# A change to a kernel

A Trainium2 kernel in raw Bass. Each change is traced through the code before it is run; then its result is given, and at the end why.

## The inputs

From the reference program:

~~~python
kernel_name = 'mk_conv_seq_d2_conv_nchw128_r4_f4dc82'
~~~

The reference program's inputs, by name, type and shape:

~~~text
x: float32 [32, 32, 16, 16]
L0_conv_ln1_w: float32 [32]
L0_conv_ln2_w: float32 [32]
L0_conv_dw_w: float32 [16, 1, 3, 3]
L0_conv_dw_b: float32 [16]
L0_conv_qkvl_w: float32 [32, 16, 1, 1]
L0_conv_qkvl_b: float32 [32]
L0_conv_fc1_w: float32 [128, 32, 1, 1]
L0_conv_fc1_b: float32 [128]
L0_conv_pos_w: float32 [128, 1, 3, 3]
L0_conv_pos_b: float32 [128]
L0_conv_fc2_w: float32 [32, 128, 1, 1]
L0_conv_fc2_b: float32 [32]
L1_conv_Wq: float32 [32, 32]
L1_conv_bq: float32 [32]
L1_conv_Wk: float32 [32, 32]
L1_conv_bk: float32 [32]
L1_conv_Wv: float32 [32, 32]
L1_conv_bv: float32 [32]
~~~

## The kernel

This version passes the check below. Parts that the changes do not touch are left out, as marked.

~~~python
from contextlib import ExitStack
import concourse.bass as bass
from concourse import mybir
ALU = mybir.AluOpType
ACT = mybir.ActivationFunctionType
F32 = mybir.dt.float32
AX_X = mybir.AxisListType.X
P = 128
C = 32
G = P // C
B = 32
SIDE = 16
NPIX = SIDE * SIDE
HALVES = 2
SLOTS = B // G
CHUNKS = SLOTS // 2
BANK = 512
C2, C4 = C // 2, C // 4
HID = 128
ROW = SIDE + 1
ROWS = SIDE + 2
IMAGE = ROWS * ROW
INNER = ROW + 1
CLASSES = 4
POOLED = NPIX // 4
QK = 2 * G * C4
LN_EPS = 1e-5
PROBS = 2
TAPS = [(dy, dx) for dy in (-1, 0, 1) for dx in (-1, 0, 1)]
CENTRE = 4
TAP_ORDER = [4, 0, 1, 2, 3, 5, 6, 7, 8]
LOW = (0, 1, 2, 3)
HIGH = (4, 5, 6, 7)
def columns(sizes):
    at, out = 0, {}
    for name, n in sizes:
        out[name] = (at, at + n)
        at += n
    return out, at
FIRST_COLS, FIRST_N = columns([("centre", C), ("mean", C), ("ln1_w", 1), ("ln2_w", 1)])
SECOND_COLS, SECOND_N = columns([
# ... lines 42 to 44 left out
THIRD_COLS, THIRD_N = columns([
    ("fc1_w", HID), ("fc1_b", 1), ("taps", 9 * C), ("pos_b", G), ("fc2_w", C), ("fc2_rot", G * C),
    ("fc2_b", 1), ("wq", C), ("wk", C), ("wv", P), ("bq", 1), ("bk", 1), ("bv", P),
])
def quadrant(q):
    return slice(C * q, C * (q + 1))
def rotated(g, t):
    return (g + t) % G
def build(nc, x_in, first_in, second_in, third_in, out):
    with ExitStack() as ctx:
        def sb(name, shape):
            return ctx.enter_context(nc.sbuf_tensor(name, shape, F32))
        def sem(name):
            return ctx.enter_context(nc.semaphore(name))
        ps = ctx.enter_context(nc.psum_tensor("ps", [P, 8, BANK], F32))
# ... lines 60 to 65 left out
        hpad = sb("hpad", [P, (SLOTS * G + 1) * IMAGE])
        parity = sb("parity", [P, CHUNKS, CLASSES * P])
        swapped = sb("swapped", [P, CHUNKS, BANK])
        rstd = sb("rstd", [P, CHUNKS, BANK])
# ... lines 70 to 78 left out
        res1 = sb("res1", [P, CHUNKS, BANK])
        m = sb("m", [P, CHUNKS, BANK])
        acc = sb("acc", [P, 2 * G, BANK])
        X = sb("X", [P, CHUNKS, BANK])
        v_tok = sb("v_tok", [P, SLOTS, 2 * P])
        prob = sb("prob", [P, PROBS * G, 2 * NPIX])
        smax = sb("smax", [P, SLOTS, 2 * G])
        row_sum = sb("row_sum", [P, SLOTS, 2 * G])
        row_inv = sb("row_inv", [P, SLOTS, 2 * G])
        def c1(name):
            return first[:, FIRST_COLS[name][0]:FIRST_COLS[name][1]]
        def c2(name):
            return second[:, SECOND_COLS[name][0]:SECOND_COLS[name][1]]
        def c3(name):
            return third[:, THIRD_COLS[name][0]:THIRD_COLS[name][1]]
        def slot(buf, s):
            return buf[:, s // 2, (s % 2) * NPIX:(s % 2 + 1) * NPIX]
        def slots(ap):
            return ap.rearrange("p (t n) -> p t n", n=NPIX)
        def in_rows(ap):
            return ap.rearrange("p (y s) -> p y s", s=SIDE)
        def padded(buf, first, n, tap):
            dy, dx = TAPS[tap]
            off = first * IMAGE + INNER + dy * ROW + dx
            return buf[:, off:off + n * IMAGE].rearrange("p (i y s) -> p i y s", i=n, s=ROW)[:, :, 0:SIDE, 0:SIDE]
        def h_first(k, g):
            return (G * k + g) * 2
        def two(banks):
            lo, hi = banks
            return ps[:, lo:hi + 1:hi - lo, :]
        def pair(banks, k):
            return two(banks[2 * (k % 2):2 * (k % 2) + 2])[:, :, 0:NPIX]
        def acc_buf(k, g):
            return acc[:, G * (k % 2) + g, :]
        x_loaded = [sem(f"x_loaded{k}") for k in range(CHUNKS)]
# ... lines 114 to 125 left out
        attn_conv, attn_gelu, mixed, res1_ready = (
            sem("attn_conv"), sem("attn_gelu"), sem("mixed"), sem("res1_ready"))
        fc1_done, hid_gelu, conv_done, conv_gelu, fc2_done, X_ready = (
            sem("fc1_done"), sem("hid_gelu"), sem("conv_done"), sem("conv_gelu"), sem("fc2_done"), sem("X_ready"))
        q_proj, k_proj, q_ready, k_ready, v_proj, v_ready = (
            sem("q_proj"), sem("k_proj"), sem("q_ready"), sem("k_ready"), sem("v_proj"), sem("v_ready"))
        scores_done, max_ready, exp_done, v_scaled, av_done, y_ready, stored = (
            sem("scores_done"), sem("max_ready"), sem("exp_done"), sem("v_scaled"), sem("av_done"),
            sem("y_ready"), sem("stored"))
        dve_chain = sem("dve_chain")
        block = ctx.enter_context(nc.Block())
        @block.sync
        def _(sp):
            def load(k):
                sp.dma_start(x[:, k, :], x_in[:, k * BANK:(k + 1) * BANK]).then_inc(x_loaded[k], 16)
            load(0)
            load(1)
            sp.dma_start(second[:, :], second_in).then_inc(second_loaded, 16)
            load(2)
            load(3)
            sp.dma_start(third[:, :], third_in).then_inc(third_loaded, 16)
            for k in range(CHUNKS):
                sp.wait_ge(y_ready, 2 * k + 2)
                sp.dma_start(out[:, k * BANK:(k + 1) * BANK], m[:, k, :]).then_inc(stored, 16)
            sp.wait_ge(stored, 16 * CHUNKS)
        @block.gpsimd
        def _(pool):
            def zero_border(buf, n, zeroed):
                rows = buf[:, 0:n * IMAGE].rearrange("p (i y s) -> p i y s", i=n, s=ROW)
                below = buf[:, IMAGE - ROW:IMAGE - ROW + n * IMAGE].rearrange("p (i c) -> p i c", i=n)
                pool.memset(buf[:, 0:ROW], 0.0).then_inc(zeroed, 1)
                pool.memset(below[:, :, 0:2 * ROW], 0.0).then_inc(zeroed, 1)
                pool.memset(rows[:, :, 1:SIDE + 1, 0:1], 0.0).then_inc(zeroed, 1)
            pool.memset(eps_col[:, :], LN_EPS).then_inc(eps_set, 1)
            zero_border(npad, SLOTS, attn_border_zeroed)
            pool.memset(kf[:, :, :], 0.0).then_inc(kf_zeroed, 1)
            pool.memset(att_blocks[:, :, :], 0.0).then_inc(blocks_zeroed, 1)
            pool.wait_ge(second_loaded, 16)
            pool.tensor_copy(mix_w[:, :, :], c2("keep").unsqueeze(1).to_broadcast([P, SLOTS, C])
                             ).then_inc(mix_preset, 1)
            zero_border(hpad, SLOTS * G, mlp_border_zeroed)
        @block.tensor
        def _(pe):
            def centre(ln, k, banks):
                for t in range(2):
                    s = 2 * k + t
                    for g in range(G):
                        last = pe.matmul(ps[quadrant(rotated(g, s)), banks[s % 4], 0:NPIX], c1("centre")[quadrant(g), :],
                                         slot((x, res1)[ln], s)[quadrant(g), :], start=True, stop=True)
                last.then_inc(centred[ln], 1)
            def variance(ln, k, banks):
                pe.wait_ge(squared[ln], k + 1)
                for t in range(2):
                    s = 2 * k + t
                    for g in range(G):
                        q = rotated(g, s)
                        last = pe.matmul(ps[quadrant(g), banks[s % 4], 0:NPIX], c1("mean")[quadrant(q), :],
                                         slot(swapped, s)[quadrant(q), :], start=True, stop=True)
                last.then_inc(var_ready[ln], 1)
            def qk(H, bank):
                for a in range(2):
                    k = 2 * H + a
                    pe.wait_ge(parity_split, CLASSES * (k + 1))
                    for cl in range(CLASSES):
                        at = (a * CLASSES + cl) * QK
                        last = pe.matmul(ps[:, bank, at:at + QK], parity[:, k, cl * P:(cl + 1) * P],
                                         c2("qk_w"), start=True, stop=True)
                last.then_inc(qk_proj, 1)
            def attn_conv_taps(H, lo, hi, banks):
                for i in range(lo, hi):
                    tap = TAP_ORDER[i]
                    for t in range(G):
                        s = G * H + t
                        for g in range(G):
                            last = pe.matmul(ps[quadrant(rotated(g, s)), banks[t], 0:NPIX],
                                             c2("attn_taps")[quadrant(g), tap * C:(tap + 1) * C],
                                             padded(npad[quadrant(g), :], s, 1, tap),
                                             start=i == 0, stop=i == 8)
                if hi == 9:
                    last.then_inc(attn_conv, 1)
            def pool_queries(H, bank):
                pe.wait_ge(qk_gelu, H + 1)
                q_cols = qk_tok[:, H, :].rearrange("p (a k w d) -> p a k w d", a=2, k=CLASSES, w=2)
                for cl in range(CLASSES):
                    last = pe.matmul(ps[:, bank, 0:QK], c2("pool")[:, cl * P:(cl + 1) * P],
                                     q_cols[:, :, cl, 0, :], start=cl == 0, stop=cl == CLASSES - 1)
                last.then_inc(q_pooled, 1)
            def channel_scores(H, banks):
                pe.wait_ge(k_pooled, H + 1)
                pe.wait_ge(q_scaled, H + 1)
                for half in range(2):
                    rows = slice(POOLED * half, POOLED * (half + 1))
                    for a in range(2):
                        for g in range(G):
                            q = rotated(g, 2 * a + half)
                            last = pe.matmul(ps[quadrant(q), banks[half], a * C4:(a + 1) * C4],
                                             kf[rows, 2 * H + a, quadrant(g)],
                                             qf[rows, 2 * H + a, g * C4:(g + 1) * C4], start=True, stop=True)
                last.then_inc(att_scores, 1)
            def turn(H, bank):
                pe.wait_ge(att_placed, H + 1)
                for t in range(G):
                    for q in range(G):
                        last = pe.matmul(ps[quadrant(q), bank, t * C4:(t + 1) * C4],
                                         att_blocks[quadrant(q), H, t * C:(t + 1) * C],
                                         c2("ident")[quadrant(q), :], start=True, stop=True)
                last.then_inc(att_turned, 1)
            def mix(H, banks):
                pe.wait_ge(mix_ready, H + 1)
                pe.wait_ge(attn_gelu, 2 * H + 2)
                for t in range(G):
                    s = G * H + t
                    for g in range(G):
                        q = rotated(g, s)
                        last = pe.matmul(ps[quadrant(g), banks[t], 0:NPIX], mix_w[quadrant(q), s, :],
                                         slot(swapped, s)[quadrant(q), :],
                                         start=True, stop=True)
                last.then_inc(mixed, 1)
            def fc1(k, g, bank):
                pe.matmul(ps[:, bank, :], c3("fc1_w")[quadrant(g), :], m[quadrant(g), k, :],
                          start=True, stop=True).then_inc(fc1_done, 1)
            def fc1_all(k, banks):
                pe.wait_ge(normed[1], k + 1)
                for g in range(G):
                    fc1(k, g, banks[g])
            def conv_taps(k, lo, hi, banks):
                for i in range(lo, hi):
                    tap = TAP_ORDER[i]
                    for g in range(G):
                        for r in range(G):
                            last = pe.matmul(ps[quadrant(rotated(r, g)), banks[g], :],
                                             c3("taps")[quadrant(r), tap * C:(tap + 1) * C],
                                             padded(hpad[quadrant(r), :], h_first(k, g), 2, tap), start=i == 0, stop=i == 8)
                if hi == 9:
                    last.then_inc(conv_done, 1)
            def fc2_hidden(k, bank):
                for g in range(G):
                    pe.matmul(ps[quadrant(g), bank, :], c3("fc2_w"), padded(hpad, h_first(k, g), 2, CENTRE),
                              start=True, stop=False)
            def fc2_conv(k, bank):
                for g in range(G):
                    pe.wait_ge(conv_gelu, G * k + g + 1)
                    last = pe.matmul(ps[quadrant(g), bank, :], c3("fc2_rot")[:, g * C:(g + 1) * C], acc_buf(k, g),
                                     start=False, stop=True)
                last.then_inc(fc2_done, 1)
            def project(w, k, banks):
                for t in range(2):
                    for g in range(G):
                        last = pe.matmul(ps[quadrant(rotated(g, 2 * k + t)), banks[t], 0:NPIX],
                                         c3(w)[quadrant(g), :], slot(X, 2 * k + t)[quadrant(g), :],
                                         start=True, stop=True)
                return last
            def queries(k, banks):
                pe.wait_ge(X_ready, k + 1)
                project("wq", k, banks).then_inc(q_proj, 1)
            def keys(k, banks):
                pe.wait_ge(q_ready, k + 1)
                project("wk", k, banks).then_inc(k_proj, 1)
            def values(k, bank):
                pe.wait_ge(X_ready, k + 1)
                for t in range(2):
                    for jt in range(2):
                        at = (2 * t + jt) * P
                        last = pe.matmul(ps[:, bank, at:at + P], X[:, k, at:at + P], c3("wv"), start=True, stop=True)
                last.then_inc(v_proj, 1)
            def scores(s, quadrants, banks):
                for jt in range(2):
                    for q in quadrants:
                        last = pe.matmul(ps[:, banks[q], jt * NPIX:(jt + 1) * NPIX],
                                         slot(swapped, s)[quadrant(q), jt * P:(jt + 1) * P],
                                         slot(rstd, s)[quadrant(q), :], start=True, stop=True)
                last.then_inc(scores_done, 1)
            def weighted_values(s, bank):
                pe.wait_ge(v_scaled, s + 1)
                for jt in range(2):
                    for g in range(G):
                        at = jt * P + g * C
                        last = pe.matmul(ps[quadrant(g), bank, 0:NPIX], v_tok[:, s, at:at + C],
                                         prob[:, G * (s % PROBS) + g, jt * NPIX:(jt + 1) * NPIX],
                                         start=jt == 0, stop=jt == 1)
                last.then_inc(av_done, 1)
            pe.wait_ge(first_loaded, 16)
            pe.wait_ge(x_loaded[0], 16)
            centre(0, 0, LOW)
            pe.wait_ge(x_loaded[1], 16)
# ... lines 311 to 355 left out
            pe.wait_ge(hid_gelu, 2)
            conv_taps(0, 0, 1, LOW)
            pe.wait_ge(attn_gelu, 4)
            fc1_all(1, HIGH)
            conv_taps(0, 1, 3, LOW)
            pe.wait_ge(hid_gelu, 4)
            mix(1, HIGH)
            conv_taps(0, 3, 4, LOW)
            pe.wait_ge(res1_ready, 3)
            centre(1, 2, HIGH)
            conv_taps(0, 4, 5, LOW)
            pe.wait_ge(res1_ready, 4)
            centre(1, 3, HIGH)
            conv_taps(0, 5, 6, LOW)
            variance(1, 2, HIGH)
            variance(1, 3, HIGH)
            conv_taps(0, 6, 9, LOW)
            pe.wait_ge(log_ready[1], 4)
            conv_taps(1, 0, 3, HIGH)
            pe.wait_ge(conv_gelu, 1)
            fc2_hidden(0, 0)
            pe.wait_ge(normed[1], 3)
            pe.wait_ge(conv_gelu, 4)
            fc1(2, 0, 2)
            fc1(2, 1, 3)
            fc2_conv(0, 0)
            conv_taps(1, 3, 4, HIGH)
            pe.wait_ge(hid_gelu, 5)
            fc1(2, 2, 2)
            fc1(2, 3, 3)
            queries(0, (0, 1))
            conv_taps(1, 4, 5, HIGH)
            pe.wait_ge(hid_gelu, 6)
            values(0, 3)
            keys(0, (0, 1))
            conv_taps(1, 5, 6, HIGH)
            pe.wait_ge(k_ready, 1)
            pe.wait_ge(v_ready, 1)
            scores(0, range(G), LOW)
            conv_taps(1, 6, 8, HIGH)
            pe.wait_ge(exp_done, 2)
            scores(1, (0, 1), LOW)
            conv_taps(1, 8, 9, HIGH)
            pe.wait_ge(exp_done, 4)
            scores(1, (2, 3), LOW)
            pe.wait_ge(exp_done, 5)
            weighted_values(0, 0)
            pe.wait_ge(exp_done, 8)
            pe.wait_ge(y_ready, 1)
            weighted_values(1, 0)
            pe.wait_ge(y_ready, 2)
            conv_taps(2, 0, 2, LOW)
            pe.wait_ge(conv_gelu, 5)
            fc2_hidden(1, 4)
            pe.wait_ge(normed[1], 4)
            pe.wait_ge(conv_gelu, 8)
            fc1(3, 0, 6)
            fc1(3, 1, 7)
            fc2_conv(1, 4)
            conv_taps(2, 2, 3, LOW)
            pe.wait_ge(hid_gelu, 7)
            fc1(3, 2, 6)
            fc1(3, 3, 7)
            queries(1, (4, 5))
            conv_taps(2, 3, 4, LOW)
            pe.wait_ge(hid_gelu, 8)
            values(1, 7)
            keys(1, (4, 5))
            conv_taps(2, 4, 5, LOW)
            pe.wait_ge(k_ready, 2)
            pe.wait_ge(v_ready, 2)
            scores(2, range(G), HIGH)
            conv_taps(2, 5, 7, LOW)
            pe.wait_ge(exp_done, 10)
            scores(3, (0, 1), HIGH)
            conv_taps(2, 7, 8, LOW)
            pe.wait_ge(exp_done, 12)
            scores(3, (2, 3), HIGH)
            conv_taps(2, 8, 9, LOW)
            pe.wait_ge(exp_done, 13)
            weighted_values(2, 4)
            pe.wait_ge(exp_done, 16)
            pe.wait_ge(y_ready, 3)
            weighted_values(3, 4)
            pe.wait_ge(y_ready, 4)
            conv_taps(3, 0, 2, HIGH)
            pe.wait_ge(conv_gelu, 9)
            fc2_hidden(2, 0)
            fc2_conv(2, 0)
            conv_taps(3, 2, 3, HIGH)
            queries(2, (0, 1))
            values(2, 3)
            keys(2, (0, 1))
            conv_taps(3, 3, 4, HIGH)
            pe.wait_ge(k_ready, 3)
            pe.wait_ge(v_ready, 3)
            scores(4, range(G), LOW)
            conv_taps(3, 4, 6, HIGH)
            pe.wait_ge(exp_done, 18)
            scores(5, (0, 1), LOW)
            conv_taps(3, 6, 7, HIGH)
            pe.wait_ge(exp_done, 20)
            scores(5, (2, 3), LOW)
            conv_taps(3, 7, 9, HIGH)
            pe.wait_ge(exp_done, 21)
            weighted_values(4, 0)
            pe.wait_ge(exp_done, 24)
            weighted_values(5, 1)
            pe.wait_ge(conv_gelu, 13)
            fc2_hidden(3, 4)
            fc2_conv(3, 4)
            queries(3, (4, 5))
            values(3, 7)
            keys(3, (4, 5))
            pe.wait_ge(k_ready, 4)
            pe.wait_ge(v_ready, 4)
            scores(6, range(G), HIGH)
            pe.wait_ge(y_ready, 6)
            scores(7, range(G), LOW)
            pe.wait_ge(exp_done, 7 * G)
            weighted_values(6, 4)
            pe.wait_ge(exp_done, 8 * G)
            weighted_values(7, 0)
        @block.scalar
        def _(act):
            def square(ln, k, banks):
                act.wait_ge(centred[ln], k + 1)
                act.activation(slots(swapped[:, k, :]), pair(banks, k), ACT.Square
                               ).then_inc(squared[ln], 1)
            def inverse_root(ln, k, banks):
                act.wait_ge(var_ready[ln], k + 1)
                act.activation(slots(rstd[:, k, :]), pair(banks, k), ACT.Ln, bias=eps_col[:, :]
                               ).then_inc(log_ready[ln], 1)
                act.wait_ge(log_ready[ln], k + 1)
                act.activation(rstd[:, k, :], rstd[:, k, :], ACT.Exp, scale=-0.5).then_inc(rstd_ready[ln], 1)
            def qk_act(H, bank):
                act.wait_ge(qk_proj, H + 1)
                act.activation(qk_tok[:, H, :], ps[:, bank, :], ACT.Gelu).then_inc(qk_gelu, 1)
            def scale_queries(H, bank):
                act.wait_ge(q_pooled, H + 1)
                act.activation(qf[:, 2 * H:2 * H + 2, :], ps[:, bank, 0:QK].rearrange("p (a d) -> p a d", a=2),
                               ACT.Copy, scale=1.0 / 9.0).then_inc(q_scaled, 1)
            def channel_exp(H):
                act.wait_ge(att_shifted, H + 1)
                act.activation(att[:, H, :], att[:, H, :], ACT.Exp).then_inc(att_exp, 1)
            def attn_act(k, banks):
                act.wait_ge(attn_conv, k // 2 + 1)
                act.activation(slots(swapped[:, k, :]), pair(banks, k), ACT.Gelu,
                               bias=c2("attn_b")).then_inc(attn_gelu, 1)
            def hidden(k, g, banks):
                act.wait_ge(fc1_done, G * k + g + 2)
                act.activation(padded(hpad, h_first(k, g), 4, CENTRE),
                               two(banks).rearrange("p g (t y s) -> p (g t) y s", t=2, s=SIDE),
                               ACT.Gelu, bias=c3("fc1_b")).then_inc(hid_gelu, 1)
            def conv_act(k, banks):
                act.wait_ge(conv_done, k + 1)
                if k >= 2:
                    act.wait_ge(fc2_done, k - 1)
                for g in range(G):
                    act.activation(acc_buf(k, g), ps[:, banks[g], :], ACT.Gelu, bias=c3("pos_b")[:, g:g + 1]
                                   ).then_inc(conv_gelu, 1)
            def keys(k, banks):
                act.wait_ge(k_proj, k + 1)
                act.activation(slots(swapped[:, k, :]), two(banks)[:, :, 0:NPIX], ACT.Identity, bias=c3("bk")
                               ).then_inc(k_ready, 1)
            def pixel_exp(s, banks):
                if s >= PROBS:
                    act.wait_ge(av_done, s - PROBS + 1)
                for q in range(G):
                    g = (q - s) % G
                    act.wait_ge(max_ready, G * s + q + 1)
                    for jt in range(2):
                        last = act.activation(prob[:, G * (s % PROBS) + g, jt * NPIX:(jt + 1) * NPIX],
                                              ps[:, banks[q], jt * NPIX:(jt + 1) * NPIX], ACT.Exp,
                                              bias=smax[:, s, 2 * q + jt:2 * q + jt + 1],
                                              accum_out=row_sum[:, s, jt * G + g:jt * G + g + 1])
                    last.then_inc(exp_done, 1)
            exp_tables, gelu_tables = "natural_log_exp_and_others", "gelu_and_others"
            act.dma_start(first[:, :], first_in).then_inc(first_loaded, 16)
# ... lines 535 to 563 left out
            act.wait_ge(mlp_border_zeroed, 3)
            hidden(0, 0, (0, 1))
            hidden(0, 2, (2, 3))
            attn_act(2, HIGH)
            attn_act(3, HIGH)
            hidden(1, 0, (4, 5))
            hidden(1, 2, (6, 7))
            act.preload_act_table_set(exp_tables)
            square(1, 2, HIGH)
            square(1, 3, HIGH)
            inverse_root(1, 2, HIGH)
            inverse_root(1, 3, HIGH)
            act.preload_act_table_set(gelu_tables)
            conv_act(0, LOW)
            hidden(2, 0, (2, 3))
            hidden(2, 2, (2, 3))
            act.preload_act_table_set(exp_tables)
            keys(0, (0, 1))
            pixel_exp(0, LOW)
            pixel_exp(1, LOW)
            act.preload_act_table_set(gelu_tables)
            conv_act(1, HIGH)
            hidden(3, 0, (6, 7))
            hidden(3, 2, (6, 7))
            act.preload_act_table_set(exp_tables)
            keys(1, (4, 5))
            pixel_exp(2, HIGH)
            pixel_exp(3, HIGH)
            act.preload_act_table_set(gelu_tables)
            conv_act(2, LOW)
            act.preload_act_table_set(exp_tables)
            keys(2, (0, 1))
            pixel_exp(4, LOW)
            pixel_exp(5, LOW)
            act.preload_act_table_set(gelu_tables)
            conv_act(3, HIGH)
            act.preload_act_table_set(exp_tables)
            keys(3, (4, 5))
            pixel_exp(6, HIGH)
            pixel_exp(7, LOW)
        @block.vector
        def _(dve):
            count = [0]
            def link(ins):
                count[0] += 1
                ins.then_inc(dve_chain, 1)
                dve.wait_ge(dve_chain, count[0])
            def normalise_input(k):
                dve.wait_ge(rstd_ready[0], k + 1)
                for s in (2 * k, 2 * k + 1):
                    dve.scalar_tensor_tensor(out=padded(npad, s, 1, CENTRE)[:, 0, :, :], in0=in_rows(slot(x, s)),
                                             scalar=c1("ln1_w"), in1=in_rows(slot(rstd, s)),
                                             op0=ALU.mult, op1=ALU.mult).then_inc(normed[0], 1)
            def split_parities(k):
                dve.wait_ge(normed[0], 2 * (k + 1))
                for cl in range(CLASSES):
                    dve.tensor_scalar(parity[:, k, cl * P:(cl + 1) * P].rearrange("p (t i j) -> p t i j", t=2, j=SIDE // 2),
                                      padded(npad, 2 * k, 2, CENTRE)[:, :, cl // 2::2, cl % 2::2],
                                      c2("qk_keep"), c2("qk_one"), ALU.mult, ALU.add).then_inc(parity_split, 1)
            def pool_keys(H):
                dve.wait_ge(qk_gelu, H + 1)
                k_cols = qk_tok[:, H, :].rearrange("p (a k w g d) -> p a w g d k", a=2, k=CLASSES, w=2, g=G)
                for a in range(2):
                    ins = dve.tensor_reduce(
                        kf[:, 2 * H + a, :].rearrange("p (g c) -> p g c", g=G)[:, :, 0:C4],
                        k_cols[:, a, 1, :, :, :], AX_X, ALU.max)
                ins.then_inc(k_pooled, 1)
            def softmax_in(H, banks):
                dve.wait_ge(att_scores, H + 1)
                lo, hi = banks
                raw = ps[:, lo:hi + 1:hi - lo, 0:2 * C4].rearrange("p h (a d) -> p a h d", a=2)
                peak = att_max[:, H, :].rearrange("p (a h) -> p a h", a=2)
                link(dve.tensor_reduce(peak, raw, AX_X, ALU.max))
                dve.tensor_tensor(att[:, H, :].rearrange("p (a h d) -> p a h d", a=2, h=2), raw,
                                  peak.unsqueeze(3).to_broadcast([P, 2, 2, C4]), ALU.subtract
                                  ).then_inc(att_shifted, 1)
            def softmax_out(H):
                dve.wait_ge(att_exp, H + 1)
                e = att[:, H, :].rearrange("p (t d) -> p t d", t=G)
                link(dve.tensor_reduce(att_sum[:, H, :], e, AX_X, ALU.add))
                link(dve.reciprocal(att_inv[:, H, :], att_sum[:, H, :]))
                dve.tensor_tensor(att_blocks[:, H, :].rearrange("p (t c) -> p t c", t=G)[:, :, 0:C4], e,
                                  att_inv[:, H, :].unsqueeze(2).to_broadcast([P, G, C4]), ALU.mult
                                  ).then_inc(att_placed, 1)
            def mix_weights(H, bank):
                dve.wait_ge(att_turned, H + 1)
                dve.tensor_copy(mix_w[:, G * H:G * (H + 1), C - C4:C], ps[:, bank, 0:G * C4].rearrange("p (t d) -> p t d", t=G)
                                ).then_inc(mix_ready, 1)
            def residual(k, banks):
                dve.wait_ge(mixed, k // 2 + 1)
                dve.tensor_tensor(slots(res1[:, k, :]), pair(banks, k), slots(x[:, k, :]), ALU.add
                                  ).then_inc(res1_ready, 1)
            def normalise(k):
                dve.wait_ge(rstd_ready[1], k + 1)
                dve.scalar_tensor_tensor(out=m[:, k, :], in0=res1[:, k, :], scalar=c1("ln2_w"),
                                         in1=rstd[:, k, :], op0=ALU.mult, op1=ALU.mult).then_inc(normed[1], 1)
            def finish_block(k, bank):
                dve.wait_ge(fc2_done, k + 1)
                dve.scalar_tensor_tensor(out=X[:, k, :], in0=ps[:, bank, :], scalar=c3("fc2_b"), in1=res1[:, k, :],
                                         op0=ALU.add, op1=ALU.add).then_inc(X_ready, 1)
            def queries(k, banks):
                dve.wait_ge(q_proj, k + 1)
                dve.tensor_scalar(slots(rstd[:, k, :]), two(banks)[:, :, 0:NPIX], c3("bq"), None, ALU.add
                                  ).then_inc(q_ready, 1)
            def values(k, bank):
                dve.wait_ge(v_proj, k + 1)
                dve.tensor_tensor(v_tok[:, 2 * k:2 * k + 2, :].rearrange("p t (j c) -> p (t j) c", j=2),
                                  ps[:, bank, :].rearrange("p (n c) -> p n c", c=P),
                                  c3("bv").unsqueeze(1).to_broadcast([P, 4, P]), ALU.add).then_inc(v_ready, 1)
            def maxima(s, quadrants, banks, scored):
                dve.wait_ge(scores_done, scored)
                for q in quadrants:
                    dve.tensor_reduce(smax[:, s, 2 * q:2 * q + 2], ps[:, banks[q], :].rearrange("p (j i) -> p j i", j=2),
                                      AX_X, ALU.max, negate=True).then_inc(max_ready, 1)
            def scale_values(s):
                dve.wait_ge(exp_done, G * (s + 1))
                link(dve.reciprocal(row_inv[:, s, :], row_sum[:, s, :]))
                v = v_tok[:, s, :].rearrange("p (n c) -> p n c", c=C)
                dve.tensor_tensor(v, v, row_inv[:, s, :].unsqueeze(2).to_broadcast([P, 2 * G, C]), ALU.mult
                                  ).then_inc(v_scaled, 1)
            def finish(s, bank):
                dve.wait_ge(av_done, s + 1)
                dve.tensor_tensor(slot(m, s), ps[:, bank, 0:NPIX], slot(X, s), ALU.add).then_inc(y_ready, 1)
            dve.wait_ge(first_loaded, 16)
            for k in range(CHUNKS):
                dve.wait_ge(x_loaded[k], 16)
                normalise_input(k)
# ... lines 691 to 704 left out
            softmax_out(1)
            mix_weights(1, 0)
            normalise(0)
            normalise(1)
            residual(2, HIGH)
            residual(3, HIGH)
            normalise(2)
            normalise(3)
            dve.wait_ge(third_loaded, 16)
            finish_block(0, 0)
            queries(0, (0, 1))
            values(0, 3)
            maxima(0, range(G), LOW, 1)
            maxima(1, (0, 1), LOW, 2)
            scale_values(0)
            maxima(1, (2, 3), LOW, 3)
            finish(0, 0)
            scale_values(1)
            finish(1, 0)
            finish_block(1, 4)
            queries(1, (4, 5))
            values(1, 7)
            maxima(2, range(G), HIGH, 4)
            maxima(3, (0, 1), HIGH, 5)
            scale_values(2)
            maxima(3, (2, 3), HIGH, 6)
            finish(2, 4)
            scale_values(3)
            finish(3, 4)
            finish_block(2, 0)
            queries(2, (0, 1))
            values(2, 3)
            maxima(4, range(G), LOW, 7)
            maxima(5, (0, 1), LOW, 8)
            scale_values(4)
            maxima(5, (2, 3), LOW, 9)
            finish(4, 0)
            scale_values(5)
            finish(5, 1)
            finish_block(3, 4)
            queries(3, (4, 5))
            values(3, 7)
            maxima(6, range(G), HIGH, 10)
            maxima(7, range(G), LOW, 11)
            scale_values(6)
            finish(6, 4)
            scale_values(7)
            finish(7, 0)
def kernel(x, L0_conv_ln1_w, L0_conv_ln2_w, L0_conv_dw_w, L0_conv_dw_b, L0_conv_qkvl_w, L0_conv_qkvl_b,
           L0_conv_fc1_w, L0_conv_fc1_b, L0_conv_pos_w, L0_conv_pos_b, L0_conv_fc2_w, L0_conv_fc2_b,
           L1_conv_Wq, L1_conv_bq, L1_conv_Wk, L1_conv_bk, L1_conv_Wv, L1_conv_bv):
    import numpy as np
    import concourse.bacc as bacc
    from concourse.bass_utils import run_bass_kernel_spmd
    f = np.float32
    def arr(a):
        return np.asarray(a)
    def stacked(a):
        return np.tile(arr(a).reshape(C, -1), (G, 1))
    def diagonals(taps):
        n = len(taps)
        out = np.zeros((n, 9, C), f)
        out[np.arange(n), :, np.arange(n) % C] = taps
        return out
    def turned(a):
        a = arr(a).reshape(G, C, -1)
        return np.stack([np.concatenate([a[(q - g) % G] for q in range(G)]) for g in range(G)], 1)
# ... lines 772 to 806 left out
    fc2_w = arr(L0_conv_fc2_w).reshape(C, HID).T
    def side_by_side(cols, n, **parts):
        out = np.zeros((P, n), f)
        for name, (a, b) in cols.items():
            out[:, a:b] = parts[name].reshape(P, b - a)
        return out
# ... lines 813 to 818 left out
    third = side_by_side(THIRD_COLS, THIRD_N, fc1_w=stacked(arr(L0_conv_fc1_w).reshape(HID, C).T),
# ... lines 820 to 823 left out
                         bv=np.broadcast_to(np.tile(arr(L1_conv_bv), G), (P, P)))
# ... lines 825 to 827 left out
    args = [nc.dram_tensor(n, a.shape, F32, kind="ExternalInput").ap() for n, a in arrays.items()]
    args.append(nc.dram_tensor("y", (P, CHUNKS * BANK), F32, kind="ExternalOutput").ap())
# ... lines 830 to 834 left out
~~~

## The check

Each version is built for the chip and then run in the instruction-level simulator with its race detector on. The run must end, and the outputs must be finite and agree with the reference within bounds. A version can fail by a data race, a semaphore race, a deadlock, NaN or inf, wrong values, a read of memory that it has not written, or a refusal by the build. The simulator fills memory that was never written with NaN and refuses most reads of bytes that still belong to an earlier tile. The race detector takes semaphore waits and drains, with what follows from them, as order. Queue order serves between TensorE's matmuls and transposes, except in the row-tile case below; on another engine it does not order a compute instruction's write after an earlier compute instruction's read, whatever the distance. It also counts as data races, when nothing orders them, two engines on one PSUM bank and 32-partition quadrant, reads included; two matmuls from different row tiles of one tiling mode into one bank and quadrant; and two Pool instructions in which different Q7 cores both read or both write the same 16 partitions, the cores being counted from each operand's start partition. A wait on an engine's compute instruction covers its earlier compute instructions. Most reads of SBUF or PSUM bytes last written under another tensor's name are refused, padding included.

## Change 1, to the kernel above

~~~diff
--- before.py
+++ after.py
@@ -144,10 +144,13 @@
             load(2)
             load(3)
             sp.dma_start(third[:, :], third_in).then_inc(third_loaded, 16)
-            for k in range(CHUNKS):
+            for k in range(CHUNKS - 1):
                 sp.wait_ge(y_ready, 2 * k + 2)
                 sp.dma_start(out[:, k * BANK:(k + 1) * BANK], m[:, k, :]).then_inc(stored, 16)
-            sp.wait_ge(stored, 16 * CHUNKS)
+            for s in range(SLOTS - 2, SLOTS):
+                sp.wait_ge(y_ready, s + 1)
+                sp.dma_start(out[:, s * NPIX:(s + 1) * NPIX], slot(m, s)).then_inc(stored, 16)
+            sp.wait_ge(stored, 16 * (CHUNKS + 1))
         @block.gpsimd
         def _(pool):
             def zero_border(buf, n, zeroed):
@@ -262,25 +265,39 @@
                 for g in range(G):
                     pe.matmul(ps[quadrant(g), bank, :], c3("fc2_w"), padded(hpad, h_first(k, g), 2, CENTRE),
                               start=True, stop=False)
+            def fc2_hidden_slots(k, banks):
+                for t in range(2):
+                    for g in range(G):
+                        pe.matmul(ps[quadrant(g), banks[t], 0:NPIX], c3("fc2_w"),
+                                  padded(hpad, h_first(k, g) + t, 1, CENTRE), start=True, stop=False)
+            def fc2_conv_slots(k, banks):
+                for g in range(G):
+                    pe.wait_ge(conv_gelu, G * k + g + 1)
+                    for t in range(2):
+                        ins = pe.matmul(ps[quadrant(g), banks[t], 0:NPIX], c3("fc2_rot")[:, g * C:(g + 1) * C],
+                                        acc_buf(k, g)[:, t * NPIX:(t + 1) * NPIX], start=False, stop=True)
+                        if g == G - 1:
+                            ins.then_inc(fc2_done, 1)
             def fc2_conv(k, bank):
                 for g in range(G):
                     pe.wait_ge(conv_gelu, G * k + g + 1)
                     last = pe.matmul(ps[quadrant(g), bank, :], c3("fc2_rot")[:, g * C:(g + 1) * C], acc_buf(k, g),
                                      start=False, stop=True)
                 last.then_inc(fc2_done, 1)
-            def project(w, k, banks):
-                for t in range(2):
-                    for g in range(G):
-                        last = pe.matmul(ps[quadrant(rotated(g, 2 * k + t)), banks[t], 0:NPIX],
-                                         c3(w)[quadrant(g), :], slot(X, 2 * k + t)[quadrant(g), :],
-                                         start=True, stop=True)
+            def project(w, s, bank):
+                for g in range(G):
+                    last = pe.matmul(ps[quadrant(rotated(g, s)), bank, 0:NPIX],
+                                     c3(w)[quadrant(g), :], slot(X, s)[quadrant(g), :],
+                                     start=True, stop=True)
                 return last
             def queries(k, banks):
                 pe.wait_ge(X_ready, k + 1)
-                project("wq", k, banks).then_inc(q_proj, 1)
+                project("wq", 2 * k, banks[0])
+                project("wq", 2 * k + 1, banks[1]).then_inc(q_proj, 1)
             def keys(k, banks):
                 pe.wait_ge(q_ready, k + 1)
-                project("wk", k, banks).then_inc(k_proj, 1)
+                project("wk", 2 * k, banks[0])
+                project("wk", 2 * k + 1, banks[1]).then_inc(k_proj, 1)
             def values(k, bank):
                 pe.wait_ge(X_ready, k + 1)
                 for t in range(2):
@@ -298,6 +315,8 @@
             def weighted_values(s, bank):
                 pe.wait_ge(v_scaled, s + 1)
                 for jt in range(2):
+                    if s == SLOTS - 1 and jt == 1:
+                        pe.wait_ge(v_scaled, s + 2)
                     for g in range(G):
                         at = jt * P + g * C
                         last = pe.matmul(ps[quadrant(g), bank, 0:NPIX], v_tok[:, s, at:at + C],
@@ -461,20 +480,26 @@
             weighted_values(4, 0)
             pe.wait_ge(exp_done, 24)
             weighted_values(5, 1)
-            pe.wait_ge(conv_gelu, 13)
-            fc2_hidden(3, 4)
-            fc2_conv(3, 4)
-            queries(3, (4, 5))
-            values(3, 7)
-            keys(3, (4, 5))
+            fc2_hidden_slots(3, (2, 3))
+            fc2_conv_slots(3, (2, 3))
+            pe.wait_ge(X_ready, 4)
+            pe.wait_ge(y_ready, 6)
+            project("wq", 6, 0).then_inc(q_proj, 1)
+            project("wk", 6, 1).then_inc(k_proj, 1)
+            pe.wait_ge(X_ready, 5)
+            project("wq", 7, 2).then_inc(q_proj, 1)
+            project("wk", 7, 3).then_inc(k_proj, 1)
+            pe.wait_ge(q_ready, 4)
             pe.wait_ge(k_ready, 4)
+            scores(6, range(G), HIGH)
+            values(3, 0)
+            pe.wait_ge(q_ready, 5)
+            pe.wait_ge(k_ready, 5)
             pe.wait_ge(v_ready, 4)
-            scores(6, range(G), HIGH)
-            pe.wait_ge(y_ready, 6)
             scores(7, range(G), LOW)
             pe.wait_ge(exp_done, 7 * G)
             weighted_values(6, 4)
-            pe.wait_ge(exp_done, 8 * G)
+            pe.wait_ge(exp_done, 8 * G - 2)
             weighted_values(7, 0)
         @block.scalar
         def _(act):
@@ -518,6 +543,20 @@
                 act.wait_ge(k_proj, k + 1)
                 act.activation(slots(swapped[:, k, :]), two(banks)[:, :, 0:NPIX], ACT.Identity, bias=c3("bk")
                                ).then_inc(k_ready, 1)
+            def key_slot(s, bank):
+                act.wait_ge(k_proj, s - 2)
+                act.activation(slot(swapped, s), ps[:, bank, 0:NPIX], ACT.Identity, bias=c3("bk")).then_inc(k_ready, 1)
+            def pixel_exp_by_tokens(s, banks):
+                act.wait_ge(av_done, s - PROBS + 1)
+                for jt in range(2):
+                    for q in range(G):
+                        g = (q - s) % G
+                        act.wait_ge(max_ready, G * s + q + 1)
+                        last = act.activation(prob[:, G * (s % PROBS) + g, jt * NPIX:(jt + 1) * NPIX],
+                                              ps[:, banks[q], jt * NPIX:(jt + 1) * NPIX], ACT.Exp,
+                                              bias=smax[:, s, 2 * q + jt:2 * q + jt + 1],
+                                              accum_out=row_sum[:, s, jt * G + g:jt * G + g + 1])
+                    last.then_inc(exp_done, 2)
             def pixel_exp(s, banks):
                 if s >= PROBS:
                     act.wait_ge(av_done, s - PROBS + 1)
@@ -598,9 +637,10 @@
             act.preload_act_table_set(gelu_tables)
             conv_act(3, HIGH)
             act.preload_act_table_set(exp_tables)
-            keys(3, (4, 5))
+            key_slot(6, 1)
+            key_slot(7, 3)
             pixel_exp(6, HIGH)
-            pixel_exp(7, LOW)
+            pixel_exp_by_tokens(7, LOW)
         @block.vector
         def _(dve):
             count = [0]
@@ -665,6 +705,19 @@
                 dve.wait_ge(q_proj, k + 1)
                 dve.tensor_scalar(slots(rstd[:, k, :]), two(banks)[:, :, 0:NPIX], c3("bq"), None, ALU.add
                                   ).then_inc(q_ready, 1)
+            def finish_block_slot(s, bank):
+                dve.wait_ge(fc2_done, s - 2)
+                dve.scalar_tensor_tensor(out=slot(X, s), in0=ps[:, bank, 0:NPIX], scalar=c3("fc2_b"), in1=slot(res1, s),
+                                         op0=ALU.add, op1=ALU.add).then_inc(X_ready, 1)
+            def query_slot(s, bank):
+                dve.wait_ge(q_proj, s - 2)
+                dve.tensor_scalar(slot(rstd, s), ps[:, bank, 0:NPIX], c3("bq"), None, ALU.add).then_inc(q_ready, 1)
+            def scale_values_by_tokens(s, jt):
+                dve.wait_ge(exp_done, G * s + 2 * (jt + 1))
+                link(dve.reciprocal(row_inv[:, s, jt * G:(jt + 1) * G], row_sum[:, s, jt * G:(jt + 1) * G]))
+                v = v_tok[:, s, jt * P:(jt + 1) * P].rearrange("p (n c) -> p n c", c=C)
+                dve.tensor_tensor(v, v, row_inv[:, s, jt * G:(jt + 1) * G].unsqueeze(2).to_broadcast([P, G, C]), ALU.mult
+                                  ).then_inc(v_scaled, 1)
             def values(k, bank):
                 dve.wait_ge(v_proj, k + 1)
                 dve.tensor_tensor(v_tok[:, 2 * k:2 * k + 2, :].rearrange("p t (j c) -> p (t j) c", j=2),
@@ -741,14 +794,18 @@
             finish(4, 0)
             scale_values(5)
             finish(5, 1)
-            finish_block(3, 4)
-            queries(3, (4, 5))
-            values(3, 7)
-            maxima(6, range(G), HIGH, 10)
+            finish_block_slot(6, 2)
+            finish_block_slot(7, 3)
+            query_slot(6, 0)
+            query_slot(7, 2)
+            maxima(6, (0, 1), HIGH, 10)
+            values(3, 0)
+            maxima(6, (2, 3), HIGH, 10)
             maxima(7, range(G), LOW, 11)
             scale_values(6)
             finish(6, 4)
-            scale_values(7)
+            scale_values_by_tokens(7, 0)
+            scale_values_by_tokens(7, 1)
             finish(7, 0)
 def kernel(x, L0_conv_ln1_w, L0_conv_ln2_w, L0_conv_dw_w, L0_conv_dw_b, L0_conv_qkvl_w, L0_conv_qkvl_b,
            L0_conv_fc1_w, L0_conv_fc1_b, L0_conv_pos_w, L0_conv_pos_b, L0_conv_fc2_w, L0_conv_fc2_b,
~~~

### Trace

1. The hunks in order.
 - SP: the store loop covers chunks 0-2, then slots 6 and 7 are stored on their own; `stored`, `y_ready`, `m`.
 - PE helpers: `fc2_hidden_slots`, `fc2_conv_slots` (two banks, `fc2_done` twice); `project` takes one slot and one bank; `queries`/`keys` call it twice.
 - `weighted_values`: slot 7 waits for `v_scaled` again at jt=1.
 - PE tail: chunk 3 by slots in banks 2, 3, 0, 1; `values(3, 0)`; last wait becomes `exp_done` 30.
 - ACT: `key_slot`, `pixel_exp_by_tokens` (`exp_done` by 2); calls replaced.
 - DVE: `finish_block_slot`, `query_slot`, `scale_values_by_tokens`; tail reordered.

2. Stores. Chunks 0, 1, 2 wait for `y_ready` 2, 4, 6; slots 6, 7 wait for 7 and 8. `out[:, 1536:1792]` and `out[:, 1792:2048]` take `slot(m, 6)` and `slot(m, 7)`, which are the two halves of `m[:, 3, :]`. Five DMAs give 80, and the last wait is 16 * 5 = 80. The Trainium skill says only the full count shows that all data landed; 80 is the full count of all five. Closed.

3. `fc2_hidden_slots(3, (2, 3))`. The removed wait was `conv_gelu` 13, which released bank 4 from `conv_act(3)`. Are banks 2 and 3 free? Their last users are scores of slot 5, read by `maxima(5, (2, 3), ...)` and then `pixel_exp(5)`. `pe.wait_ge(exp_done, 24)` stands just before `weighted_values(5, 1)`, and 24 is the end of slot 5; its exps wait on `max_ready`. The banks are free. The moving operand is image `h_first(3, g) + t`, one 16 x 16 image, for 256 output columns; image order matches the t order of `hidden`. One accumulation group lives in each bank and quadrant, with start once, so no other group's bits are cleared.

4. `fc2_conv_slots(3, ...)` waits `conv_gelu` 13, 14, 15, 16 and uses columns 0:256 or 256:512 of `acc_buf(3, g)`. At g=3 it raises `fc2_done` from 3 to 4 (bank 2) and 5 (bank 3). `finish_block_slot(6, 2)` waits 4, slot 7 waits 5. The wait on `conv_gelu` 16 also means ACT has left banks 4-7, which `scores(6, ..., HIGH)` later overwrites.

5. Projections. `X_ready` is 3 before; slot 6 makes 4, slot 7 makes 5. `project("wq", 6, 0)` follows `X_ready` 4 and `y_ready` 6, so `finish(4, 0)` and `finish(5, 1)` have read banks 0 and 1. After `X_ready` 5 DVE has read banks 2 and 3, so wq/wk of slot 7 may write them. Within a project call, `rotated(g, s)` sends each row tile to its own quadrant, so no two row tiles share a bank and quadrant. `q_proj` and `k_proj` reach 4 then 5, matching `s - 2`.

6. Does `scores(6)` or `values(3, 0)` collide? `q_ready` 4 follows the read of bank 0 by `query_slot(6, 0)`, and it precedes `values(3, 0)`. Before `scores(7, ..., LOW)` the waits are `q_ready` 5 (bank 2), `k_ready` 4 and 5 (banks 1 and 3), `v_ready` 4 (bank 0). All four banks are free. `values` needs both slots of X, and `X_ready` 5 was already waited for.

7. Deadlock? DVE runs X 6, X 7, query 6, query 7, `maxima(6, (0, 1))` on `scores_done` 10, `values` on `v_proj` 4, the rest of maxima 6, then maxima 7 on 11. PE issues scores 6, values, then waits `v_ready` 4, which DVE can give after two maxima. ACT's `key_slot` calls need only PE. No cycle appears. Scores calls number 1 to 9 through slot 5, so 10 and 11 agree.

8. Exp counts. `pixel_exp(6)` ends `exp_done` at 28. `pixel_exp_by_tokens(7, LOW)` adds 2 after each jt: 30, then 32. DVE waits 28 + 2 = 30 and 28 + 4 = 32. An increment of 2 departs from the Trainium skill's statement in its guide that compute semaphores increment by 1; whether the builder objects is not shown, so nothing rests on it. `row_sum` halves jt*G:(jt+1)*G match the accumulator columns, and the halves are disjoint between ACT's writes and DVE's reads. The `v_tok` half jt*P matches `at = jt * P + g * C`.

9. Does PE read `prob` of jt=1 too early? At jt=1 it waits `v_scaled` 9. Slots 0-6 give 7, and the token halves give 8 and 9; the second half waited for `exp_done` 32. The operands close through DVE.

10. Does PE write its output bank too early? `weighted_values(7, 0)` writes `ps[quadrant(g), 0, 0:NPIX]` with jt=0 after `exp_done` 30 and `v_scaled` 8. Slot 7's scores are in LOW, so bank 0 also holds q=0: jt=0 in columns 0:256, jt=1 in 256:512. On ACT the order is jt=0 for q=0..3, increment to 30, then jt=1 with q=0, which reads `ps[:, 0, 256:512]` on all 128 partitions. That read raises nothing until q=3 of jt=1 brings 32. `v_scaled` 8 comes from `scale_values_by_tokens(7, 0)`, which waits only for 30.

11. Could another wait cover that read? Before PE's first matmul of slot 7 the waits are `exp_done` 28, `v_scaled` 7, `exp_done` 30 and `v_scaled` 8; none depends on an ACT instruction later than jt=0, q=3. The `v_scaled` 9 wait stands after the four jt=0 matmuls, too late. The old wait for 32 covered this. Different columns do not help: the PSUM page of the Trainium skill says a TensorE write and a ScalarE read on one bank and quadrant collide even at disjoint columns. The pair is unordered in all four quadrants.

12. `weighted_values(6, 4)` is sound: `exp_done` 28 means ACT has finished bank 4. `finish(7, 0)` waits `av_done` 8, raised by the last matmul.

13. Weighing: the counts, shapes and other banks hold. The fault is PE's first slot-7 value matmuls in bank 0 against ACT's jt=1 exp read of bank 0, left unordered on every schedule by the lowered wait. Timing may separate them, but no semaphore does. The forecast is a data race on that PSUM bank.

Verdict before the run: it fails with a data race (chance of passing: 5 in 100).

### Result

The version failed with a data race.

~~~text
PsumBankConflict: PSUM bank conflict (core 0): PE WRITE(ps) and the earlier Activation READ(ps) both use PSUM bank 0, partitions 0-31, and nothing orders them: the earlier instruction is Activation instruction #125 and engine PE is only synchronized with Activation instructions through #124.
Prior Instruction I-1827 : ACT Activation wait:S[max_ready]>=29 out=[dt.float32@prob_set+2816:[[4096, 128], [1, 256]], dt.float32@row_sum_set+61:[[64, 128], [1, 1]]] in=[dt.float32@ps_set+256:[[4096, 128], [1, 256]], dt.float32@smax_set+57:[[64, 128], [1, 1]], 1, 0] func=ActivationFunctionType.Exp 
Current Instruction I-1581 :  PE Matmult wait:S[v_scaled]>=8 out=[dt.float32@ps_set:[[4096, 32], [1, 256]]] in=[dt.float32@prob_set+2048:[[4096, 128], [1, 256]], dt.float32@v_tok_set+1792:[[2048, 128], [1, 32]]] start_tensor_calc=True stop_tensor_calc=False tile_size=(128, 32) tile_position=(0, 0) 
~~~

## Trying a fix

Steps 10 and 11 found this: the Matmult waiting for `v_scaled` 8 writes bank 0 while Activation #125, at `ps_set+256`, reads it. Slot 7's output needs a bank that ACT has left. Bank 5 is one after `exp_done` 28, and the early wait for 30 survives.

~~~diff
--- before.py
+++ after.py
@@ -501,5 +501,5 @@
             weighted_values(6, 4)
             pe.wait_ge(exp_done, 8 * G - 2)
-            weighted_values(7, 0)
+            weighted_values(7, 5)
         @block.scalar
         def _(act):
@@ -807,5 +807,5 @@
             scale_values_by_tokens(7, 0)
             scale_values_by_tokens(7, 1)
-            finish(7, 0)
+            finish(7, 5)
 def kernel(x, L0_conv_ln1_w, L0_conv_ln2_w, L0_conv_dw_w, L0_conv_dw_b, L0_conv_qkvl_w, L0_conv_qkvl_b,
            L0_conv_fc1_w, L0_conv_fc1_b, L0_conv_pos_w, L0_conv_pos_b, L0_conv_fc2_w, L0_conv_fc2_b,
~~~

Bank 5 last held scores of slot 6, whose maxima and exps are complete at `exp_done` 28, before either value product. `finish(6, 4)` reads only bank 4, and slot 7's exps read banks 0 to 3. No count changes, and `finish` moves with the output. The remaining risk is a second fault in the tail that the first one hid; banks 0 to 3 and the token halves were recounted and hold. Chance of passing: 92 in 100.

The patched version passed the check.

The run confirms that the new output bank removes the conflict, and the check finds no second fault behind it; the patched version was not run on a chip. The patch cures the fault and adds no wait. It gives up nothing of the change: the wait for 30 stays, so jt=0's value matmuls may still begin before the second token half's exps end. Banks 6 and 7 are equally free after `exp_done` 28 and would have served.

## Why change 1 failed

The rule, in the check's text and on the Trainium skill's PSUM page alike, is that two engines on one bank and quadrant need an order, disjoint columns included. Before the change `pe.wait_ge(exp_done, 8 * G)` put every exp of slot 7 ahead of its value matmuls. On a chip the skill page measures `PSUM_COLLISION` and wrong reads when the accesses overlap; whether they overlap here is not run.

The trace in hindsight. Steps 10 and 11 decided it, and both hold: they named the pair that the race detector reported. Step 8 left open whether the builder accepts an increment of 2. The failing version was built and reached the race detector, and the patched version passed with that increment, so the build accepts it, which says nothing about the chip. Nothing decisive rested on left-out lines.

To carry over. When a wait is lowered so that a consumer on another engine starts after part of a producer's work, check every PSUM bank that the consumer reads or writes against the reads and writes of the producer's remaining work, by bank and quadrant rather than by column.
